# A change to a kernel

A Trainium2 kernel in Tile. Each change is traced through the code before it is run; then its result is given, and at the end why.

## The inputs

From the reference program:

~~~python
kernel_name = 'mk_gnn_preln_d1_gnn_r8_fca230'
_drawn_inputs = setup_inputs
def setup_inputs(seed: int=0):
    np.random.seed(seed)
    _w = jnp.asarray
    def _rec_inputs():
        import jax
        import jax.numpy as jnp
        _gk = jax.random.key(seed)
        x = -0.000202 + 1 * jax.random.normal(jax.random.fold_in(_gk, 1), (6250, 64), jnp.float32)
        _s = jax.random.randint(jax.random.fold_in(_gk, 2), (100000,), 0, 6250, jnp.int32)
        _d = jax.random.randint(jax.random.fold_in(_gk, 3), (100000,), 0, 6250, jnp.int32)
        _loop = jnp.arange(6250, dtype=jnp.int32)
        src = jnp.concatenate([_s, _d, _loop])
        dst = jnp.concatenate([_d, _s, _loop])
        _o = jnp.argsort(dst, stable=True)
        src = src[_o]
        dst = dst[_o]
        edge_attr_64 = -5.16925e-05 + 1.00005 * jax.random.normal(jax.random.fold_in(_gk, 11), (206250, 64), jnp.float32)
        return (x, src, dst, edge_attr_64)
    x, src, dst, edge_attr_64 = _rec_inputs()
    def _L0_gnn_setup():
        import jax, jax.numpy as jnp
        import numpy as np
        N_NODES = 12500
        N_EDGES = 200000
        D = 64
        key = jax.random.key(seed)
        ks = jax.random.split(key, 7)
        x = jax.random.normal(ks[0], (N_NODES, D), dtype=jnp.float32)
        edge_index = jax.random.randint(ks[1], (2, N_EDGES), 0, N_NODES, dtype=jnp.int64)
        edge_attr = jax.random.normal(ks[2], (N_EDGES, D), dtype=jnp.float32)
        s = 1.0 / np.sqrt(D)
        W1 = jax.random.normal(ks[3], (D, D), dtype=jnp.float32) * s
        b1 = jnp.zeros((D,), dtype=jnp.float32)
        W2 = jax.random.normal(ks[4], (D, D), dtype=jnp.float32) * s
        b2 = jnp.zeros((D,), dtype=jnp.float32)
        return {'x': x, 'edge_index': edge_index, 'edge_attr': edge_attr, 'W1': W1, 'b1': b1, 'W2': W2, 'b2': b2}
    _L0_gnn_all = _L0_gnn_setup()
    _L0_gnn_in = {k: v for k, v in _L0_gnn_all.items() if k in ('W1', 'b1', 'W2', 'b2')}
    del _L0_gnn_all
    return {'x': x, 'src': src, 'dst': dst, 'edge_attr_64': edge_attr_64, 'L0_gnn_W1': _L0_gnn_in['W1'], 'L0_gnn_b1': _L0_gnn_in['b1'], 'L0_gnn_W2': _L0_gnn_in['W2'], 'L0_gnn_b2': _L0_gnn_in['b2']}
def setup_inputs(seed=0):
    import zlib
    import numpy as np
    out = dict(_drawn_inputs(seed))
    spreads = {'L0_gnn_b1': (0.0, 0.8), 'L0_gnn_b2': (0.0, 0.8)}
    factors = {}
    for name, (base, spread) in spreads.items():
        noise = np.random.default_rng([zlib.crc32(name.encode()), seed]).standard_normal(out[name].shape)
        drawn = base * np.exp(spread * noise) if base else spread * noise
        out[name] = jnp.asarray(drawn.astype(out[name].dtype))
    for name, factor in factors.items():
        out[name] = (out[name] * factor).astype(out[name].dtype)
    return out
~~~

## The kernel

This version passes the check below. Parts that the changes do not touch are left out, as marked.

~~~python
from contextlib import ExitStack
import concourse.bass as bass
import concourse.tile as tile
from concourse import mybir
from concourse.bass import ds
from concourse.masks import make_identity
from concourse._compat import with_exitstack
F32 = mybir.dt.float32
I32 = mybir.dt.int32
I16 = mybir.dt.int16
BF16 = mybir.dt.bfloat16
F16 = mybir.dt.float16
AF = mybir.ActivationFunctionType
ALU = mybir.AluOpType
AX = mybir.AxisListType
DVE = mybir.EngineType.DVE
N, E, D = 6250, 206250, 64
P = 128
G = 6
GE = P * G
NG = E // GE
TE = E - NG * GE
TP, TG = 71, 6
assert TP * TG == TE
TJ = 3
TD = TJ * P - (TE - P)
C = NG * G
CT = TJ + 1
CP = C + G
W = 32
WB = 512
R = 4
NB = N // (P * R)
TN = N - NB * P * R
EPS = 1e-5
AB = 4
RV = 2
H = 3
PP, RR = 128, 49
NP = PP * RR
assert (PP - 1) * RR < N <= NP
LASTR = N - (PP - 1) * RR
PARTS, BB = 24, 2
S = 32
J = P // S
assert PARTS * BB == RR - 1 and PP == P and PARTS % J == 0
Q = PARTS * S // P
XH = 25
CUTS = [0, 13, 25, 37, 49]
assert CUTS[-1] == RR and XH in CUTS
RAW = 3
F0 = 5
SETS = 3
RG = 2 * SETS
HEAD, PAIR = 2 * RG - 1, 4 * RG - 3
SINGLES, DOUBLES = 3, 11
assert F0 + SINGLES * HEAD + DOUBLES * PAIR == NG + 1 and SETS == 3
GROUPS, RATES = [], []
g = F0
for h in range(SINGLES + 2 * DOUBLES):
    last = h >= SINGLES and (h - SINGLES) % 2
    GROUPS += [(g, g + 1), (g + 2,), (g + 3, g + 4)]
    g += 5
    GROUPS += [(g, g + 1), (g + 2,), (g + 3, g + 4)] if last else [(g, g + 1), (g + 2, g + 3), (g + 4, g + 5)]
    g += 5 if last else 6
    RATES += [4 if last else 5] * 2 * SETS
KS = len(GROUPS)
KD = KS // 2
WHOLE = [gs[0] for gs in GROUPS if len(gs) == 1]
NCH = KS // SETS
CC = SETS * 2 * H
BIAS, STEP, AMONG = 4096, 512, 1024
QW = Q // 2
PLACED = [0, 2, 6, 22, 38, NCH]
RING, AHEAD, EAS = 11, 9, 4
UP, FINE = 2.0 ** 12, 2.0 ** 11
HALF_LAST = 2.0 ** -24 * (1 + 2.0 ** -9)
NUDGE, ODD = 0.12 * 2.0 ** -12, 0.35 * 2.0 ** -12
CHECKS = [NG // 4, NG // 2, 3 * NG // 4, NG - 12]
READY = [min(NG, -(-E * P * R * (c + 1) // (N * GE)) + 1) for c in range(NB)]
# ... lines 81 to 95 left out
):
    nc = tc.nc
    ctx.enter_context(tc.manual_schedule())
    const = ctx.enter_context(tc.tile_pool(name="const", bufs=1))
    work = ctx.enter_context(tc.tile_pool(name="work", bufs=2))
    rank = ctx.enter_context(tc.tile_pool(name="rank", bufs=2))
    dram = ctx.enter_context(tc.tile_pool(name="dram", bufs=1, space=bass.MemoryType.DRAM))
    psum = ctx.enter_context(tc.tile_pool(name="psum", bufs=2, space=bass.MemoryType.PSUM))
    src_sb = const.tile([P, CP], I32, name="src_sb")
    dst_sb = const.tile([P, CP], I32, name="dst_sb")
    FIRST = (F0 + HEAD) * G
    nc.sync.dma_start(out=src_sb[:, :FIRST], in_=src_main[:, :FIRST])
    ln_stack = ExitStack()
    lnp = ln_stack.enter_context(tc.tile_pool(name="ln", bufs=2))
    assert (PP - 1) * RR + XH <= N
    xs = [lnp.tile([PP, n, D], F32, name=f"x{i}", bufs=1) for i, n in enumerate((XH, RR - XH))]
    def x_rows(r, n):
        i = r // XH
        return xs[i][:, r - i * XH:r - i * XH + n]
    eps_sb = const.tile([P, 1], F32, name="eps_sb")
    nc.vector.memset(eps_sb, EPS)
    def x_load(eng, p0, p1, r0, r1, n0):
        i = r0 // XH
        eng.dma_start(out=xs[i][p0:p1, r0 - i * XH:r1 - i * XH].rearrange("p r d -> p (r d)"),
                      in_=bass.AP(tensor=x.tensor, offset=x.offset + n0 * D,
                                  ap=[[RR * D, p1 - p0], [1, (r1 - r0) * D]]))
# ... lines 122 to 127 left out
    nc.sync.dma_start(out=dst_sb[:, :C], in_=dst_main)
    nc.sync.dma_start(out=src_sb[:, FIRST:C], in_=src_main[:, FIRST:])
    warm = const.tile([P, 1], F32, name="warm")
    nc.scalar.activation(warm, eps_sb, AF.Sqrt)
    def tail_load(t_sb, tail):
        flat = tail.rearrange("p j -> (p j)")
        nc.sync.dma_start(out=t_sb[:, CP - CT:CP - 1], in_=flat[:TJ * P].rearrange("(p j) -> p j", j=TJ))
        nc.sync.dma_start(out=t_sb[:, CP - 1:], in_=flat[TE - P:].rearrange("(p j) -> p j", j=1))
    nc.vector.memset(src_sb[:, C:CP - CT], 0.0)
    nc.vector.memset(dst_sb[:, C:CP - CT], 0.0)
    w1_sb = const.tile([P, D], F32, name="w1_sb")
    w2_sb = const.tile([P, D], F32, name="w2_sb")
    b1_sb = const.tile([P, 1], F32, name="b1_sb")
    b2_sb = const.tile([P, D], F32, name="b2_sb")
    ident = lnp.tile([P, P], F32, name="ident", bufs=1)
    make_identity(nc, ident)
    slots = const.tile([P, W], F32, name="slots")
    nc.gpsimd.iota(slots, pattern=[[1, W]], base=1, channel_multiplier=0,
                   allow_small_or_imprecise_dtypes=True)
    ones = const.tile([P, P], F32, name="ones")
    nc.vector.memset(ones, 1.0)
    from0 = const.tile([P, S, H], F16, name="from0")
    nc.gpsimd.iota(from0, pattern=[[1, S], [0, H]], base=AMONG, channel_multiplier=0, allow_small_or_imprecise_dtypes=True)
    ident_b = const.tile([P, P], BF16, name="ident_b")
    nc.vector.tensor_copy(ident_b, ident)
    from_b = const.tile([P, PARTS, H], F16, name="from_b")
    nc.gpsimd.iota(from_b, pattern=[[1, PARTS], [0, H]], base=BIAS // STEP, channel_multiplier=0,
                   allow_small_or_imprecise_dtypes=True)
    ident_h = const.tile([P, P], F16, name="ident_h")
    nc.vector.tensor_copy(ident_h, ident)
    ones_b = const.tile([P, P], F16, name="ones_b")
    nc.vector.memset(ones_b, 1.0)
    weigh_high = const.tile([P, P], F16, name="weigh_high")
    weigh_sign = const.tile([P, P], F16, name="weigh_sign")
    weigh_last = const.tile([P, P], F16, name="weigh_last")
    for t, by in ((weigh_high, FINE), (weigh_sign, 2 * FINE), (weigh_last, -FINE * HALF_LAST)):
        nc.vector.tensor_scalar_mul(t, ident, by)
    upper = const.tile([P, P], F16, name="upper")
    nc.gpsimd.affine_select(out=upper, in_=ones_b, compare_op=ALU.is_gt, fill=0.0, base=0,
                            pattern=[[1, P]], channel_multiplier=-1)
    nc.vector.scalar_tensor_tensor(upper, ident_h, float(AMONG), upper, op0=ALU.mult, op1=ALU.add)
    ids = const.tile([P, Q], F32, name="ids")
    for j in range(J):
        nc.gpsimd.iota(ids[j * S:(j + 1) * S], pattern=[[STEP * J, Q]], base=BIAS + STEP * j + AMONG,
                       channel_multiplier=1, allow_small_or_imprecise_dtypes=True)
    quarter = const.tile([P, 1], F32, name="quarter")
    for j in range(J):
        nc.vector.memset(quarter[j * S:(j + 1) * S], float(j))
    nodes_of = const.tile([P, BB + 1], F32, name="nodes_of")
    nc.gpsimd.iota(nodes_of, pattern=[[PP, BB + 1]], base=1, channel_multiplier=1, allow_small_or_imprecise_dtypes=True)
    hp = const.tile([PP, RR, 2, D], F16, name="hp")
    h_rows = dram.tile([NP, D], F32, name="h_rows")
    z = const.tile([P, N + W], F32, name="z")
    zero = const.tile([P, 1], F32, name="zero")
    nc.vector.memset(zero, 0.0)
    nc.vector.memset(z[:D, N:], 0.0)
    eas = [const.tile([P, 2, G, D], F32, name=f"ea{i}") for i in range(EAS)]
    xgs = [const.tile([P, 2, H, D], F32, name=f"xg{i}") for i in range(RING)]
    RAWS = (F0 + 1) // 2
    set_of = {g: (k, i) for k, gs in enumerate(GROUPS) for i, g in enumerate(gs)}
    set_of.update((g, (g // 2 - RAWS, g % 2)) for g in range(F0))
    def ring(ts, g):
        k, i = set_of[g]
        return ts[(k + RAWS) % len(ts)][:, i]
    raws = {}
    def rows_of(g):
        if g >= F0:
            return ring(xgs, g)
        if g not in raws:
            raws[g] = lnp.tile([P, G, D], F32, name="xr", bufs=F0)
        return raws[g]
    def attr_load(ea, g):
        if g < NG:
            nc.sync.dma_start(out=ea.rearrange("p j d -> p (j d)"),
                              in_=edge_attr[g * GE:(g + 1) * GE, :].rearrange("(p j) d -> p (j d)", j=G))
        else:
            nc.sync.dma_start(out=ea[:, G - CT:G - 1].rearrange("p j d -> p (j d)"),
                              in_=edge_attr[C * P:(C + TJ) * P, :].rearrange("(p j) d -> p (j d)", j=TJ))
            nc.sync.dma_start(out=ea[:, G - 1, :], in_=edge_attr[E - P:, :])
    beats, paces = [], []
    beat = mybir.DependencyInfo(mybir.DependencyClass.Sync, mybir.DependencyReason.ANTI)
    gathers = [0]
    def gather(xg, idx, n, rows, behind=()):
        for j in range(n):
            it = nc.gpsimd.indirect_dma_start(
                out=xg[:, j, :], out_offset=None, in_=rows[:, :],
                in_offset=bass.IndirectOffsetOnAxis(ap=idx[:, j:j + 1], axis=0))
            gathers[0] += 1
            if gathers[0] % 2 == 0:
                for _ in range(8):
                    nc.gpsimd.engine_nop()
            if j >= n - len(behind):
                tc.add_manual_dep(it.ins, behind[j - n + len(behind)].ins.name, beat, reason="pace")
    def first_col(g):
        return 0 if g < NG else G - CT
    def pool_cols(g):
        return G if g < F0 else 0 if g in WHOLE else G - H
    def fetch(g, behind=()):
        lo, hi = first_col(g), pool_cols(g)
        if hi:
            gather(rows_of(g)[:, lo:], src_sb[:, g * G + lo:g * G + hi], hi - lo, x if g < RAW else h_rows, behind[lo:])
    def load(g, behind=()):
        attr_load(ring(eas, g), g)
        fetch(g, behind)
    def attr_set(k):
        gs = GROUPS[k]
        if len(gs) == 2 and gs[1] < NG:
            g = gs[0]
            nc.sync.dma_start(out=eas[(k + RAWS) % EAS].rearrange("p g j d -> p g (j d)"),
                              in_=edge_attr[g * GE:(g + 2) * GE, :].rearrange("(g p j) d -> p g (j d)", g=2, j=G))
        else:
            for g in gs:
                attr_load(ring(eas, g), g)
    pending = [(g, j) for k in range(AHEAD, KS) for g in GROUPS[k] for j in range(first_col(g), pool_cols(g))]
    gates = [0, 0]
    def fetch_next(k, behind):
        rate = RATES[min(k + AHEAD, KS - 1)]
        gates[0] += rate
        if pending and gates[0] >= 5 * (gates[1] + 1):
            gates[1] += 1
            assert k < set_of[pending[0][0]][0] < k + RING
            g, j = pending.pop(0)
            gather(rows_of(g)[:, j:], src_sb[:, g * G + j:], 1, h_rows, [behind])
    for g in range(RAW):
        load(g)
    tail_load(dst_sb, dst_tail)
    tail_load(src_sb, src_tail)
    part = const.tile([P, NCH, CC], F16, name="part")
    node = const.tile([P, NCH, CC], F16, name="node")
    assert PARTS <= S
    assert 3 * CC * max(to - c for c, to in zip(PLACED, PLACED[1:])) <= 2 * WB
    def in_all(t, n):
        return t[:, :n].unsqueeze(1).to_broadcast([P, RG, n, H])
    def over(t, n):
        return t.rearrange("p (g j) -> p g j", j=H).unsqueeze(2).to_broadcast([P, RG, n, H])
    def stretches(t_sb, c0, c1):
        wide = c0 >= 2 * SINGLES
        n, size, chunks = ((c1 - c0) // 4, PAIR, 4) if wide else ((c1 - c0) // 2, HEAD, 2)
        assert n * chunks == c1 - c0 and (wide or c1 <= 2 * SINGLES)
        g0 = GROUPS[c0 * SETS][0]
        t = t_sb[:, g0 * G:(g0 + n * size) * G].rearrange("p (e g j) -> p e g j", g=size, j=G)
        parts = []
        for w in range(chunks):
            a = GROUPS[(c0 + w) * SETS][0] - g0
            if len(GROUPS[(c0 + w) * SETS + 1]) == 1:
                parts += [(t[:, :, a:a + 2, G - H:], w, slice(0, 2)),
                          (t[:, :, a + 2:a + 3].rearrange("p e o (g j) -> p e (o g) j", j=H), w, slice(2, 4)),
                          (t[:, :, a + 3:a + 5, G - H:], w, slice(4, RG))]
            else:
                parts += [(t[:, :, a:a + RG, G - H:], w, slice(0, RG))]
        return chunks, parts
    def places(c0, c1):
        n = c1 - c0
        held = [work.tile([P, WB], F32, name="ow").bitcast(I16) for _ in range(2)]
        def at(i):
            return held[i // 3][:, i % 3 * n * CC:][:, :n * CC].rearrange("p (c s) -> p c s", s=CC)
        own, off, row, second, third = at(0), at(1), at(3), at(4), at(5).bitcast(F16)
        chunks, parts = stretches(src_sb, c0, c1)
        for src, w, gs in parts:
            nc.vector.tensor_copy(own.rearrange("p c s -> p (c s)")
                                  .rearrange("p (e w g j) -> p e w g j", w=chunks, g=RG, j=H)[:, :, w, gs], src)
            yield
        nc.vector.tensor_scalar(row, own, 1.0 / RR, 0.5 / RR + 0.5, op0=ALU.mult, op1=ALU.add)
        yield
        nc.vector.scalar_tensor_tensor(off, row, float(-RR), own, op0=ALU.mult, op1=ALU.add)
        yield
        it = nc.vector.tensor_scalar(second, off, 1.0 / PARTS, (RR + 0.5) / PARTS - 0.5, op0=ALU.mult, op1=ALU.add)
        if c0 == 2:
            paces.append(it)
        yield
        nc.vector.scalar_tensor_tensor(node[:, c0:c1], second, float(PP), row, op0=ALU.mult, op1=ALU.add)
        yield
        nc.vector.tensor_scalar(third, second, float(BB), quarter[:, 0:1], op0=ALU.is_equal, op1=ALU.mult)
        yield
        nc.vector.scalar_tensor_tensor(off, second, float(-PARTS), off, op0=ALU.mult, op1=ALU.add)
        yield
        it = nc.vector.scalar_tensor_tensor(part[:, c0:c1], off, float(RR + BIAS // STEP), third, op0=ALU.add, op1=ALU.add)
        if c0 == 2:
            paces.append(it)
    spot_rows = dram.tile([NCH * CC, P], BF16, name="spot_rows")
    made = {}
    ats, marks, holds, ranks, spot_i = {}, {}, {}, {}, {}
    def rank_at(c):
        ats[c] = rank.tile([P, RG, PARTS, H], F16, name="at")
        nc.vector.tensor_tensor(ats[c], over(part[:, c], PARTS), in_all(from_b, PARTS), ALU.is_equal)
    def rank_count(c):
        ps = psum.tile([P, RG, PARTS, H], F32, name="rows", bufs=1)
        at = ats[c]
        nc.tensor.matmul(ps, upper, at, start=True, stop=False)
        for d in range(1, H):
            last = nc.tensor.matmul(ps[:, :, :, d:], ones_b, at[:, :, :, :H - d], start=False, stop=(d == H - 1))
        if c < 3:
            beats.append(last)
        made[c] = ps
    def rank_of(c):
        ranks[c] = rank.tile([P, CC], F16, name="rank_of")
        with nc.allow_low_precision("a rank and AMONG make a whole number below 2048"):
            nc.vector.tensor_reduce(ranks[c].rearrange("p (g j) -> p g j", j=H),
                                    made.pop(c).rearrange("p g m j -> p g j m"), AX.X, ALU.max)
        yield
        spot_i[c] = rank.tile([P, CC], I16, name="spot_i")
        it = nc.vector.scalar_tensor_tensor(spot_i[c], part[:, c], float(STEP), ranks[c], op0=ALU.mult, op1=ALU.add)
        if c == 0:
            paces.append(it)
    mark_rows = [const.tile([P, RG, S, H], F16, name=f"marks{i}") for i in range(2)]
    for t in mark_rows:
        nc.vector.memset(t, 0.0)
    def rank_marks(c):
        marks[c] = mark_rows[c % 2]
        nc.vector.tensor_tensor(marks[c][:, :, :PARTS], ats.pop(c), over(node[:, c], PARTS), ALU.mult)
    def rank_holds(c):
        holds[c] = rank.tile([P, RG, S, H], F16, name="holds", bufs=1)
        it = nc.vector.tensor_tensor(holds[c], over(ranks[c], S), in_all(from0, S), ALU.is_equal)
        if c == 0:
            paces.append(it)
    def rank_fits(c):
        rk = ranks.pop(c).rearrange("p (g j) -> p g j", j=H)
        pieces = ((0, 2, G - H), (2, 4, 0), (4, RG, G - H)) if len(GROUPS[c * SETS + 1]) == 1 else ((0, RG, G - H),)
        for u, to, c0 in pieces:
            g = GROUPS[c * SETS + u // 2][0]
            if c0:
                mine = slot[:, g * G:(g + to - u) * G].rearrange("p (g j) -> p g j", j=G)[:, :, c0:]
            else:
                mine = slot[:, g * G:(g + 1) * G].rearrange("p (g j) -> p g j", j=H)
            nc.vector.scalar_tensor_tensor(mine, rk[:, u:to], float(AMONG + S), mine, op0=ALU.is_lt, op1=ALU.mult)
            yield
    def rank_turn(c):
        turned = psum.tile([CC, P], BF16, name="rows", bufs=1)
        nc.tensor.transpose(turned, spot_i.pop(c).bitcast(BF16), ident_b)
        made[c] = turned
    def rank_turned(c):
        turned = made.pop(c)
        sp = rank.tile([CC, P], BF16, name="sp")
        nc.scalar.copy(sp, turned)
        nc.sync.dma_start(out=spot_rows[c * CC:(c + 1) * CC, :], in_=sp)
    lines = {}
    def source(c):
        n = RG // 2
        ps = psum.tile([n * S, 2, n * S], F32, name="rows", bufs=1)
        mk, oh = marks.pop(c), holds.pop(c)
        for u in range(2):
            for t in range(H):
                row = lambda a: a[:, u * n:(u + 1) * n, :, t].rearrange("p g s -> p (g s)")
                last = nc.tensor.matmul(ps[:, u], row(mk), row(oh), start=(t == 0), stop=(t == H - 1))
        if c < 2:
            beats.append(last)
        made[c] = ps
    def sourced(c):
        ps, n = made.pop(c), RG // 2
        col = rank.tile([PARTS, RG * S], I16, name="source")
        for i in range(n):
# ... lines 379 to 381 left out
        if not odd:
            lines[e] = dram.tile([SETS, PARTS, 4 * S], I16, name="source_row", bufs=3)
        u = odd * RG
        for to in (4, 6) if not odd else (8, 12):
            d, v, n = u // 4, u % 4 * S, (to - u) * S
            nc.sync.dma_start(out=lines[e][d, :, v:v + n], in_=col[:, (u - odd * RG) * S:][:, :n])
            u = to
    half_banks = [psum.tile([P, 512], F32, name=f"half{i}", bufs=1) for i in range(3)]
    pick_banks = [[psum.tile([P, 512], F32, name=f"pick{i}{j}", bufs=1) for j in range(2)] for i in range(2)]
# ... lines 391 to 393 left out
    def next_turn():
        turns_made[0] += 1
        return turns[turns_made[0] % 4]
    def ln_head(r, n):
        xv = x_rows(r, n)
        s = lnp.tile([PP, n], F32, name="ln_s")
        nc.vector.tensor_reduce(s, xv, AX.X, ALU.add)
        nc.vector.tensor_scalar_mul(s, s, 1.0 / D)
        nc.vector.tensor_tensor(xv, xv, s.unsqueeze(2).to_broadcast([PP, n, D]), ALU.subtract)
        sq = lnp.tile([PP, n, D], F32, name="ln_sq")
        nc.scalar.activation(sq, xv, AF.Square)
        return r, n, sq
    def ln_var(r, n, sq):
        v = lnp.tile([PP, n], F32, name="ln_v")
        nc.vector.tensor_reduce(v, sq, AX.X, ALU.add)
        nc.scalar.activation(v, v, AF.Sqrt, bias=eps_sb[:PP], scale=1.0 / D)
        return r, n, v
    def ln_rows(r, n, v):
        h = x_rows(r, n)
        nc.vector.reciprocal(v, v)
        nc.vector.tensor_scalar_mul(v, v, UP)
        nc.vector.scalar_tensor_tensor(h, h, 0.0, v.unsqueeze(2).to_broadcast([PP, n, D]),
                                       op0=ALU.max, op1=ALU.mult)
        nc.sync.dma_start(
            out=h_rows.rearrange("(p r) d -> p r d", r=RR)[:, r:r + n].rearrange("p r d -> p (r d)"),
            in_=h.rearrange("p r d -> p (r d)"),
        )
        return r, n, h
    turned_rows = []
    def ln_turn(r, m, h):
        for i in range(0, m, 4):
            n = min(4, m - i)
            pt = next_turn()[:D].rearrange("d (u p) -> d u p", u=4)
            for u in range(n):
                nc.tensor.transpose(pt[:, u, :], h[:, i + u, :], ident[:PP, :PP])
            turned_rows.append((pt, r + i, n))
    def ln_turned():
        zv = z[:D, :NP].rearrange("d (p r) -> d p r", r=RR)
        for pt, r, n in turned_rows:
            nc.scalar.activation(zv[:, :, r:r + n], pt[:, :n].rearrange("d u p -> d p u"), AF.Copy, scale=1.0 / UP)
        turned_rows.clear()
    def ln_parts(r, m, h):
        hi, lo = hp[:, r:r + m, 0], hp[:, r:r + m, 1]
        rest = lnp.tile([PP, m, D], F32, name="rest")
        sign = lnp.tile([PP, m, D], F16, name="sign")
        nc.scalar.copy(hi, h)
        nc.scalar.mul(rest, h, FINE)
        yield
        nc.vector.scalar_tensor_tensor(rest, hi, -FINE, rest, op0=ALU.mult, op1=ALU.add)
        nc.vector.scalar_tensor_tensor(lo, hi, NUDGE, rest, op0=ALU.mult, op1=ALU.add)
        yield
        nc.vector.tensor_tensor(rest, lo, rest, ALU.subtract)
        nc.vector.scalar_tensor_tensor(sign, hi, ODD, rest, op0=ALU.mult, op1=ALU.is_lt)
        yield
        nc.scalar.activation(sign, sign, AF.Copy, bias=1.0, scale=-2.0)
        yield
        nc.vector.tensor_tensor(hi, hi, sign, ALU.mult)
    def add_attr(y, xg, ea):
        nc.vector.scalar_tensor_tensor(y, xg, 1.0 / UP, ea, op0=ALU.mult, op1=ALU.add)
    def combine(xg, ea, n):
        add_attr(xg[:, :n], xg[:, :n], ea[:, :n])
        nc.scalar.activation(ea[:, :n], xg[:, :n], AF.Relu)
        return ea
    left = const.tile([P, CP], I16, name="left")
    flag = const.tile([1, 1], I32, name="flag")
    most = const.tile([P, len(CHECKS)], F32, name="most")
    def find_left(i):
# ... lines 461 to 465 left out
        nc.vector.scalar_tensor_tensor(lf, sl, float(W), lf, op0=ALU.is_gt, op1=ALU.add)
# ... lines 467 to 475 left out
        done = const.tile([1, NG + 1], F32, name="done")
        for c in range(-1, NB):
            to = READY[c + 1] + 1 if c + 1 < NB else NG + 1
            fr = READY[c] + 1 if c >= 0 else 0
            if fr < to:
                nc.vector.memset(done[:, fr:to], float(P * R * (c + 1)))
        nc.vector.tensor_tensor(done, base, done, ALU.is_lt)
        yield
        late = const.tile([1, 1], F32, name="late")
        nc.vector.tensor_reduce(late, done, AX.X, ALU.max)
        nc.vector.tensor_reduce(most[:, :1], most, AX.X, ALU.max)
        pf = psum.tile([P, R * D], F32, name="rows", bufs=1)
# ... lines 488 to 490 left out
    def starts_for(g):
        if 0 <= g <= NG and g not in starts:
            g -= g % RV
            n = min(RV, NG + 1 - g)
            _, vals = nc.values_load_multi_w_load_instructions(
                dst_sb[0:1, g * G:(g + n - 1) * G + 1:G], engines=(DVE,), min_val=0, max_val=N - 1,
                skip_runtime_bounds_check_because="dst holds numbers of nodes")
            for k, v in enumerate(vals):
                starts[g + k] = v
    backs, sources, spots, found, picked, halves = {}, {}, {}, {}, {}, [0]
    def source_load(d):
        sources[d] = rank.tile([P, PARTS * 4 * S], I16, name="sources", bufs=2)
        nc.sync.dma_start(out=sources[d], in_=lines[d // SETS][d % SETS].rearrange("(o m) s -> o (m s)", o=1)
                          .to_broadcast([P, PARTS * 4 * S]))
    def spot_load(d):
        spots[d] = rank.tile([P, 4 * H * P], BF16, name="spots", bufs=1)
        nc.sync.dma_start(out=spots[d], in_=spot_rows[d * 4 * H:(d + 1) * 4 * H, :]
                          .rearrange("(o t) s -> o (t s)", o=1).to_broadcast([P, 4 * H * P]))
    def find(d):
        found[d] = hot.tile([P, PARTS * BB + J, 4, S], F16, name="found")
        nc.vector.tensor_scalar(found[d][:, BB * PARTS:].rearrange("p m u s -> p (m u s)"),
                                sources[d][:, :J * 4 * S], nodes_of[:, BB:], None, op0=ALU.is_equal)
        yield
        for b in range(BB):
            for m in (0, PARTS // 2):
                nc.vector.tensor_scalar(
                    found[d][:, b * PARTS + m:b * PARTS + m + PARTS // 2].rearrange("p m u s -> p (m u s)"),
                    sources[d][:, m * 4 * S:(m + PARTS // 2) * 4 * S], nodes_of[:, b:b + 1], None, op0=ALU.is_equal)
                yield
        sources.pop(d)
    def back(d):
        backs[d] = hot.tile([P, QW, 2, 4 * H, P], F16, name="backs")
        for q in range(QW):
            for w in range(2):
                nc.vector.tensor_scalar(backs[d][:, q, w].rearrange("p t s -> p (t s)"), spots[d].bitcast(I16),
                                        ids[:, w * QW + q:w * QW + q + 1], None, op0=ALU.is_equal)
                yield
        spots.pop(d)
    across, turned = {}, {}
    def next_half():
        halves[0] += 1
        return half_banks[halves[0] % 3]
    def across_of(d, q):
# ... lines 534 to 537 left out
        for j in range(J):
            m = q * J + j
            for b in range(BB):
                last = nc.tensor.matmul(ps[:, j * P:(j + 1) * P], hp[:, b * PARTS + m].rearrange("p t d -> p (t d)"),
                                        found[d][:, b * PARTS + m].rearrange("p u s -> p (u s)"),
                                        start=(b == 0 and q > 0), stop=(b == BB - 1 and (q > 0 or j == J - 1)))
        beats.append(last)
        across[d, q] = hot.tile([P, 4, J, S], F16, name="across", bufs=3)
        nc.scalar.copy(across[d, q].rearrange("p u j s -> p j u s"), ps.rearrange("p (j u s) -> p j u s", j=J, u=4))
    def turn_of(d, q):
        ps, ac = next_half(), across.pop((d, q))
        for u in range(4):
            last = nc.tensor.matmul(ps[:, u * P:(u + 1) * P], ac[:, u].rearrange("p j s -> p (j s)"), ident_h,
                                    start=True, stop=True)
        turned[d, q] = ps
        return last
    def turn_out(d, q):
        if q == 0:
            picked[d] = hot.tile([P, Q, 4, 2 * D], F16, name="picked")
        nc.scalar.copy(picked[d][:, q].rearrange("p u d -> p (u d)"), turned.pop((d, q)))
    def pick(k, i, t):
        d, u = k // 2, k % 2 * 2 + i
        ps = pick_banks[k % 2][i][:, :2 * H * D].rearrange("p (w t d) -> p w t d", w=2, t=H)
        for q in range(Q):
            it = nc.tensor.matmul(ps[:, :, t], backs[d][:, q % QW, q // QW, u * H + t, :],
                                  picked[d][:, q, u].rearrange("p (w d) -> p w d", w=2), start=(q == 0), stop=(q == Q - 1))
            if (u * H + t) % 2 == q // QW and q % QW == QW - 1 and (u * H + t) % (2 * H) < 2 * H - 1:
                fetch_next(k, it)
    def norm_edges(xg):
        s = work.tile([P, G], F32, name="raw_s")
        nc.vector.tensor_reduce(s, xg, AX.X, ALU.add)
        nc.vector.tensor_scalar_mul(s, s, 1.0 / D)
        it = nc.vector.tensor_tensor(xg, xg, s.unsqueeze(2).to_broadcast([P, G, D]), ALU.subtract)
        paces.append(it)
        sq = lnp.tile([P, G, D], F32, name="raw_sq")
        nc.scalar.activation(sq, xg, AF.Square)
        fill()
        v = work.tile([P, G], F32, name="raw_v")
        paces.append(nc.vector.tensor_reduce(v, sq, AX.X, ALU.add))
        nc.scalar.activation(v, v, AF.Sqrt, bias=eps_sb, scale=1.0 / D)
        fill()
        nc.vector.reciprocal(v, v)
        it = nc.vector.scalar_tensor_tensor(xg, xg, 0.0, v.unsqueeze(2).to_broadcast([P, G, D]),
                                       op0=ALU.max, op1=ALU.mult)
        paces.append(it)
    aggs, hots, msgs = {}, {}, {}
    def sum_into_z(g):
        at = starts[g]
        nc.vector.tensor_tensor(z[:, ds(at, W)], z[:, ds(at, W)], aggs.pop(g), ALU.add)
    def one_hot(gs):
        n = len(gs) * G
        g = gs[0]
        if g < F0 - 1:
            oh = lnp.tile([P, G, W], F32, name="oh_raw", bufs=F0)
        else:
            oh = work.tile([P, 2 * G, W], F32, name="oh", bufs=2)
        mine = slots if g < F0 else slots_in[set_of[g][0] % 2]
        it = nc.vector.tensor_tensor(
            oh[:, :n], slot[:, g * G:g * G + n].unsqueeze(2).to_broadcast([P, n, W]),
            mine.unsqueeze(1).to_broadcast([P, n, W]), ALU.is_equal)
        if g < F0:
            paces.append(it)
        for i, g in enumerate(gs):
            hots[g] = oh[:, i * G:(i + 1) * G]
    def first_messages(g):
        ea, xg = ring(eas, g), rows_of(g)
        if g < RAW:
            norm_edges(xg)
            nc.vector.tensor_tensor(ea, ea, xg, ALU.add)
        else:
            add_attr(ea, xg, ea)
        nc.scalar.activation(ea, ea, AF.Relu)
        msgs[g] = ea
    fetched = {}
    def picks_of(k, i):
        return pick_banks[k % 2][i][:, :2 * H * D].rearrange("p (w s) -> p w s", w=2)
    def decode_parts(k, i):
        if i == 0:
            fetched[k] = (work.tile([P, 2, 2, H * D], F16, name="both", bufs=1),
                          work.tile([P, 2, H * D], F16, name="minus", bufs=1))
        both, minus = fetched[k]
        nc.scalar.copy(both[:, i], picks_of(k, i))
        nc.scalar.activation(minus[:, i], both[:, i, 0], AF.Relu, scale=-1.0)
    def decode_sum(k, i):
        both, minus = fetched[k]
        terms = (weigh_high, both[:, i, 0]), (ident_h, both[:, i, 1]), (weigh_sign, minus[:, i]), (weigh_last, minus[:, i])
        for j, (weights, rows) in enumerate(terms):
            nc.tensor.matmul(picks_of(k, i)[:, 0], weights, rows, start=(j == 0), stop=(j == len(terms) - 1))
    def decode(k):
        n = len(GROUPS[k])
        ea, xg = eas[(k + RAWS) % EAS][:, :n], xgs[(k + RAWS) % RING]
        to = ea[:, :, G - H:] if n == 2 else ea[:, 0].rearrange("p (i j) d -> p i j d", i=2)
        for i in range(2):
            one = to[:, i].rearrange("p j d -> p (j d)")
            nc.vector.scalar_tensor_tensor(one, picks_of(k, i)[:, 0], 1.0 / (UP * FINE), one, op0=ALU.mult, op1=ALU.add)
            yield
        if n == 2:
            nc.vector.scalar_tensor_tensor(ea[:, :, :G - H].rearrange("p g j d -> p g (j d)"), xg.rearrange("p g j d -> p g (j d)"),
                                           1.0 / UP, ea[:, :, :G - H].rearrange("p g j d -> p g (j d)"), op0=ALU.mult, op1=ALU.add)
            yield
    def messages(k):
        gs = GROUPS[k]
        msg = eas[(k + RAWS) % EAS][:, :len(gs)]
        nc.scalar.activation(msg, msg, AF.Relu)
        for i, g in enumerate(gs):
            msgs[g] = msg[:, i]
    def window_of(g):
        k, i = set_of[g]
        if k < -1:
            return pick_banks[1][i][:, 3 * P + (k + RAWS) * W:][:, :W]
        return pick_banks[k % 2][i][:, 3 * P:][:, :W]
    def window_sum(g):
        lo, oh, msg, pa = first_col(g), hots.pop(g), msgs.pop(g), window_of(g)
        for j in range(lo, G):
            i = (j - lo) % 2
            last = nc.tensor.matmul(pa[i * D:(i + 1) * D], msg[:, j, :], oh[:, j, :], start=(j < lo + 2), stop=(j >= G - 2))
        aggs[g] = pa
        return last
    xbs = {}
    def old_rows(c):
        n0 = c * P * R
        p, r = (P, R) if c < NB else (TN, 1)
        xb = work.tile([P, R, D], F32, name="xb")
        nc.sync.dma_start(out=xb[:p, :r].rearrange("p r d -> p (r d)"),
                          in_=x[n0:n0 + p * r, :].rearrange("(p r) d -> p (r d)", r=r))
        return xb
    def parts_of(c):
        if c < NB:
            return (slice(0, D), 0, P // 2, R), (slice(D, P), P // 2, P // 2, R)
        return ((slice(0, D), 0, TN, 1),)
    def hidden(c):
        p1 = psum.tile([P, P // 2 * R], F32, name="rows", bufs=1)
        xb = xbs.pop(c) if c in xbs else old_rows(c)
        h1 = work.tile([P, R, P // 2], F32, name="h1").rearrange("f r p -> f (r p)")
        for at, p0, p, r in parts_of(c):
            n0 = c * P * R + p0 * r
            nc.tensor.matmul(p1[at, :p * r], w1_sb, z[:, n0:n0 + p * r], start=True, stop=True)
        rows = slice(0, at.stop)
        nc.scalar.activation(h1[rows, :p * r].rearrange("d (r p) -> d r p", r=r),
                             p1[rows, :p * r].rearrange("d (p r) -> d r p", r=r), AF.Relu, bias=b1_sb[rows])
        return h1, xb
    def result(c, h1, xb, bank=None):
        p2 = psum.tile([P, R * D], F32, name="rows", bufs=1) if bank is None else bank[:, :R * D]
        for at, p0, p, r in parts_of(c):
            for k in range(r):
                nc.tensor.matmul(p2[p0:p0 + p, k * D:(k + 1) * D], h1[at, k * p:(k + 1) * p], w2_sb[at],
                                 start=True, stop=True)
        p = p0 + p
        o = work.tile([P, R, D], F32, name="o")
        nc.scalar.copy(o[:p, :r].rearrange("p r d -> p (r d)"), p2[:p, :r * D])
        return o, xb
    def base_rows(c, xb):
        p, r = (P, R) if c < NB else (TN, 1)
        nc.vector.tensor_tensor(xb[:p, :r], xb[:p, :r], b2_sb[:p].unsqueeze(1).to_broadcast([p, r, D]), ALU.add)
    def store(c, o, xb, queue=nc.sync):
        n0 = c * P * R
        p, r = (P, R) if c < NB else (TN, 1)
        nc.vector.tensor_tensor(o[:p, :r], o[:p, :r], xb[:p, :r], ALU.add)
        queue.dma_start(out=out[n0:n0 + p * r, :].rearrange("(p r) d -> p (r d)", r=r),
                        in_=o[:p, :r].rearrange("p r d -> p (r d)"))
    hid, res = {}, {}
    def blocks_behind(gs):
        for c in sorted(hid):
            res[c] = result(c, *hid.pop(c))
        for c in range(NB):
            if READY[c] in gs:
                hid[c] = hidden(c)
    def blocks_out():
        for c in sorted(res):
            if c not in ready:
                ready.add(c)
            else:
                base_rows(c, res[c][1])
                store(c, *res.pop(c))
    ready = set()
    def groups_of(k):
        if k >= 0:
            return GROUPS[k]
        return [g for g in range(F0) if set_of[g][0] == k]
    def chunk(i, then):
        if i % (2 * SETS) == 0 and 0 <= i // (2 * SETS) < NCH:
            then(i // (2 * SETS))
    def is_set(k):
        return 0 <= k < KS
    searches = []
    def sums(k):
        for g in groups_of(k):
            last = window_sum(g)
        beats.append(last)
    def adds(k):
        for g in groups_of(k):
            sum_into_z(g)
            yield
    def weave(*steps):
        steps = [step for step in steps if step is not None]
        while steps:
            steps = [step for step in steps if next(step, True) is None]
    def counting(k, *steps):
        for step in steps:
            c, r = divmod(k + COUNTED[step], SETS)
            if r == 0 and 0 <= c < NCH:
                weave(step(c))
    def counted_by_columns(k):
        for step in (rank_of, rank_at, rank_marks, rank_holds, rank_fits):
            c, r = divmod(k + COUNTED[step], SETS)
            if r == 0 and 0 <= c < NCH:
                yield from step(c) or (None,)
    COUNTED = {rank_at: 13, rank_count: 11, rank_of: 10, rank_turn: 9,
               rank_turned: 9, rank_marks: 9, rank_holds: 9, rank_fits: 9, source: 8, sourced: 8}
    def searching(u):
        for c, to in zip(PLACED[2:], PLACED[3:]):
            if u == max(0, 2 * RG * (c // 2) - 60):
                searches.append(places(c, to))
        for _ in range(2 if u < 2 * RG else 1):
            if searches and next(searches[0], True):
                searches.pop(0)
    def across_at(a):
        if a < KD * Q:
            across_of(*divmod(a, Q))
    def turn_at(a):
        if a < KD * Q:
            turn_of(*divmod(a, Q))
            turn_out(*divmod(a, Q))
    def banked_steps(k):
        if k:
            yield from decode(k - 1)
            one_hot(GROUPS[k - 1])
            yield
        if k > 1:
            yield from adds(k - 3)
    def other_steps(k):
        for g in groups_of(k - 2):
            starts_for(g)
        searching(2 * k)
        yield
        blocks_out()
        yield
        searching(2 * k + 1)
    def compares(k):
        d, odd = divmod(k, 2)
        if not odd and d + 2 < KD:
            yield from find(d + 2)
        if odd and d + 1 < KD:
            yield from back(d + 1)
# ... lines 782 to 785 left out
        for _ in range(3):
# ... lines 787 to 828 left out
    def fill():
        while split:
            if next(split[0], True) is None:
                return
            split.pop(0)
    slot = const.tile([P, CP], I16, name="slot")
    base = const.tile([1, NG + 1], F32, name="base")
    def bases():
        nc.vector.tensor_copy(dst_sb[0:1, C:C + 1], dst_sb[0:1, CP - CT:CP - CT + 1])
        nc.vector.tensor_copy(base, dst_sb[0:1, 0:C + 1:G])
        pb = psum.tile([P, P * R], F32, name="rows", bufs=1)
        nc.tensor.matmul(pb[:, :NG + 1], ones[0:1, :], base, start=True, stop=True)
        return pb
    def slots_of_edges(pb):
        it = nc.vector.scalar_tensor_tensor(
            slot[:, :C].rearrange("p (g j) -> p g j", j=G),
            dst_sb[:, :C].rearrange("p (g j) -> p g j", j=G), 1.0,
            pb[:, :NG].unsqueeze(2).to_broadcast([P, NG, G]), op0=ALU.add, op1=ALU.subtract)
        paces.append(it)
        nc.vector.scalar_tensor_tensor(
            slot[:, CP - CT:], dst_sb[:, CP - CT:], 1.0,
            pb[:, NG:NG + 1].to_broadcast([P, CT]), op0=ALU.add, op1=ALU.subtract)
        nc.vector.memset(slot[:TD, CP - 1:], 0.0)
        nc.vector.memset(slot[:, C:CP - CT], 1.0)
    for _ in places(0, 2):
        pass
    rank_at(0)
    quarters = list(zip(CUTS, CUTS[1:]))
    heads = [ln_head(r, to - r) for r, to in quarters[:2]]
    rows = []
    for r, to in quarters[2:]:
        v = ln_var(*heads.pop(0))
        heads.append(ln_head(r, to - r))
        rows.append(ln_rows(*v))
    for v in [ln_var(*heads.pop(0)) for _ in range(2)]:
# ... lines 864 to 876 left out
    nc.sync.dma_start(out=w1_sb[D:], in_=w1)
    for half_of in (slice(0, D), slice(D, P)):
        nc.sync.dma_start(out=w2_sb[half_of], in_=w2)
        nc.sync.dma_start(out=b1_sb[half_of], in_=b1.rearrange("(d o) -> d o", o=1))
    nc.sync.dma_start(out=b2_sb, in_=b2.rearrange("(o d) -> o d", o=1).to_broadcast([P, D]))
    for _ in places(2, PLACED[2]):
        pass
    slots_of_edges(pb)
    weave(rank_fits(0))
    load(RAW, paces[:1])
    source_load(0)
    spot_load(0)
    for g in range(F0):
# ... lines 890 to 910 left out
        ln_turned()
        if g < len(rows):
            ln_turn(*rows[g])
        if g >= 1:
            beats.append(window_sum(g - 1))
        if g == 0:
            load(4, paces[1:5])
        if g == 1:
            load(5, paces[5:8])
            load(6, paces[8:11])
        if g == 2:
            load(7)
            fetch(8, paces[11:14])
        if g == 3:
            fetch(9, paces[14:17])
            fetch(10, beats[-3:])
        if g == 4:
            for later in range(11, 21):
                fetch(later, beats[-3:])
    while split:
        fill()
    for step in (rank_of, rank_marks, rank_holds, rank_fits, rank_turn, rank_turned, source, sourced):
        weave(step(2))
    rank_at(3)
    rank_count(3)
    weave(rank_of(3))
    rank_at(4)
    ln_stack.close()
    hot = ctx.enter_context(tc.tile_pool(name="hot", bufs=2))
# ... lines 940 to 951 left out
    source_load(2)
    for to in slots_in:
        nc.vector.tensor_copy(to, slots)
    weave(adds(-3))
    weave(adds(-2))
    for k in range(KS):
        both_units(k)
    assert not searches and not pending
    any_left = nc.values_load(flag[0:1, 0:1], min_val=0, max_val=P * N)
    xbs[NB] = old_rows(NB)
    decode_sum(KS - 1, 0)
    decode_parts(KS - 1, 1)
    decode_sum(KS - 1, 1)
    decoded, summed = decode(KS - 1), adds(KS - 3)
    messages(KS - 2)
    one_hot(GROUPS[KS - 1])
    weave(decoded, summed)
    messages(KS - 1)
    for k in (KS - 2, KS - 1):
        for g in groups_of(k):
            starts_for(g)
    sums(KS - 2)
    weave(adds(KS - 2))
    sums(KS - 1)
    for g in range(KS - 4, KS - 1):
        behind.extend(groups_of(g))
    blocks_behind(behind)
    for c in sorted(res):
        base_rows(c, res[c][1])
        store(c, *res.pop(c))
    weave(adds(KS - 1))
    ends = dict(hid)
    for c in range(NB):
        if READY[c] in groups_of(KS - 1):
            ends[c] = hidden(c)
    ends[NB] = hidden(NB)
# ... lines 988 to 991 left out
    for c in sorted(res):
        store(c, *res[c], nc.scalar if c == NB else nc.sync)
    def all_windows(msg, lf, n):
        for w in range(0, N, WB):
            wn = min(WB, N - w)
            lw = work.tile([P, G], F32, name="lw")
            nc.vector.tensor_scalar(lw[:, :n], lf, float(w), None, op0=ALU.subtract)
            pw = psum.tile([D, WB], F32, name="rows", bufs=1)
            for j in range(n):
                ow = work.tile([P, WB], F32, name="ow")
                nc.vector.tensor_scalar(ow[:, :wn], wide[:, :wn], lw[:, j:j + 1], None, op0=ALU.is_equal)
                nc.tensor.matmul(pw[:, :wn], msg[:, j, :], ow[:, :wn], start=(j == 0), stop=(j == n - 1))
            nc.vector.tensor_tensor(z[:D, w:w + wn], z[:D, w:w + wn], pw[:, :wn], ALU.add)
    wide = hot.tile([P, PARTS * BB + J, 4, S], F16, name="found").rearrange("p m u s -> p (m u s)").bitcast(F32)[:, :WB]
    with tc.If(any_left > 0):
        nc.gpsimd.iota(wide, pattern=[[1, WB]], base=1, channel_multiplier=0, allow_small_or_imprecise_dtypes=True)
        with tc.For_i(0, NG, 1) as i:
            idx = work.tile([P, G], I32, name="idx")
            lf = work.tile([P, G], F32, name="lf")
            nc.vector.tensor_copy(idx, src_sb[:, ds(i * G, G)])
            nc.vector.tensor_copy(lf, left[:, ds(i * G, G)])
            ea = eas[0][:, 0]
# ... lines 1014 to 1018 left out
        ea = eas[0][:, 0]
        attr_load(ea, NG)
        xa = xgs[0].rearrange("p g j d -> p (g j) d")
        gather(xa[:, G - CT:], src_sb[:, CP - CT:], CT, h_rows)
        all_windows(combine(xa[:, G - CT:], ea[:, G - CT:], CT), left[:, CP - CT:], CT)
        for c in range(NB + 1):
# ... lines 1025 to 1027 left out
_OUTS = [((N, D), 'float32')]
def kernel(x, src, dst, edge_attr_64, L0_gnn_W1, L0_gnn_b1, L0_gnn_W2, L0_gnn_b2):
# ... lines 1030 to 1034 left out
    def groups(a):
        a = _np.asarray(a)
        main = a[:NG * GE].reshape(NG, P, G).transpose(1, 0, 2).reshape(P, NG * G)
        return main, a[NG * GE:].reshape(TP, TG)
# ... lines 1039 to 1046 left out
    for name, a in ins.items():
        a = _np.ascontiguousarray(a)
        arrays[f"in_{name}_dram"] = a
        args.append(nc.dram_tensor(f"in_{name}_dram", a.shape, _mybir.dt.from_np(a.dtype), kind="ExternalInput").ap())
    for i, (shape, dtype) in enumerate(_OUTS):
        dt = _mybir.dt.from_np(_np.dtype(dtype))
        args.append(nc.dram_tensor(f"out_{i}_dram", shape, dt, kind="ExternalOutput").ap())
# ... lines 1054 to 1059 left out
~~~

## The check

Each version is built for the chip and then run in the instruction-level simulator with its race detector on. The run must end, and the outputs must be finite and agree with the reference within bounds. A version can fail by a data race, a semaphore race, a deadlock, NaN or inf, wrong values, a read of memory that it has not written, or a refusal by the build. The simulator fills memory that was never written with NaN and refuses most reads of bytes that still belong to an earlier tile. Tile gives a tile its slot at its first write; tiles of one tag take their slots in the order in which the code first writes them, while other ready work may be reordered; a deadlock over slots is found when the kernel is built.

## Change 1, to the kernel above

~~~diff
--- before.py
+++ after.py
@@ -52,18 +52,8 @@
 F0 = 5
 SETS = 3
 RG = 2 * SETS
-HEAD, PAIR = 2 * RG - 1, 4 * RG - 3
-SINGLES, DOUBLES = 3, 11
-assert F0 + SINGLES * HEAD + DOUBLES * PAIR == NG + 1 and SETS == 3
-GROUPS, RATES = [], []
-g = F0
-for h in range(SINGLES + 2 * DOUBLES):
-    last = h >= SINGLES and (h - SINGLES) % 2
-    GROUPS += [(g, g + 1), (g + 2,), (g + 3, g + 4)]
-    g += 5
-    GROUPS += [(g, g + 1), (g + 2,), (g + 3, g + 4)] if last else [(g, g + 1), (g + 2, g + 3), (g + 4, g + 5)]
-    g += 5 if last else 6
-    RATES += [4 if last else 5] * 2 * SETS
+assert (NG + 1 - F0) % RG == 0 and SETS == 3
+GROUPS = [(g, g + 1) for g in range(F0, NG + 1, 2)]
 KS = len(GROUPS)
 KD = KS // 2
 WHOLE = [gs[0] for gs in GROUPS if len(gs) == 1]
@@ -103,7 +93,7 @@
     psum = ctx.enter_context(tc.tile_pool(name="psum", bufs=2, space=bass.MemoryType.PSUM))
     src_sb = const.tile([P, CP], I32, name="src_sb")
     dst_sb = const.tile([P, CP], I32, name="dst_sb")
-    FIRST = (F0 + HEAD) * G
+    FIRST = (F0 + 2 * RG) * G
     nc.sync.dma_start(out=src_sb[:, :FIRST], in_=src_main[:, :FIRST])
     ln_stack = ExitStack()
     lnp = ln_stack.enter_context(tc.tile_pool(name="ln", bufs=2))
@@ -221,7 +211,7 @@
     def first_col(g):
         return 0 if g < NG else G - CT
     def pool_cols(g):
-        return G if g < F0 else 0 if g in WHOLE else G - H
+        return G if g < F0 else G - H
     def fetch(g, behind=()):
         lo, hi = first_col(g), pool_cols(g)
         if hi:
@@ -239,12 +229,8 @@
             for g in gs:
                 attr_load(ring(eas, g), g)
     pending = [(g, j) for k in range(AHEAD, KS) for g in GROUPS[k] for j in range(first_col(g), pool_cols(g))]
-    gates = [0, 0]
     def fetch_next(k, behind):
-        rate = RATES[min(k + AHEAD, KS - 1)]
-        gates[0] += rate
-        if pending and gates[0] >= 5 * (gates[1] + 1):
-            gates[1] += 1
+        if pending:
             assert k < set_of[pending[0][0]][0] < k + RING
             g, j = pending.pop(0)
             gather(rows_of(g)[:, j:], src_sb[:, g * G + j:], 1, h_rows, [behind])
@@ -260,33 +246,16 @@
         return t[:, :n].unsqueeze(1).to_broadcast([P, RG, n, H])
     def over(t, n):
         return t.rearrange("p (g j) -> p g j", j=H).unsqueeze(2).to_broadcast([P, RG, n, H])
-    def stretches(t_sb, c0, c1):
-        wide = c0 >= 2 * SINGLES
-        n, size, chunks = ((c1 - c0) // 4, PAIR, 4) if wide else ((c1 - c0) // 2, HEAD, 2)
-        assert n * chunks == c1 - c0 and (wide or c1 <= 2 * SINGLES)
-        g0 = GROUPS[c0 * SETS][0]
-        t = t_sb[:, g0 * G:(g0 + n * size) * G].rearrange("p (e g j) -> p e g j", g=size, j=G)
-        parts = []
-        for w in range(chunks):
-            a = GROUPS[(c0 + w) * SETS][0] - g0
-            if len(GROUPS[(c0 + w) * SETS + 1]) == 1:
-                parts += [(t[:, :, a:a + 2, G - H:], w, slice(0, 2)),
-                          (t[:, :, a + 2:a + 3].rearrange("p e o (g j) -> p e (o g) j", j=H), w, slice(2, 4)),
-                          (t[:, :, a + 3:a + 5, G - H:], w, slice(4, RG))]
-            else:
-                parts += [(t[:, :, a:a + RG, G - H:], w, slice(0, RG))]
-        return chunks, parts
     def places(c0, c1):
         n = c1 - c0
         held = [work.tile([P, WB], F32, name="ow").bitcast(I16) for _ in range(2)]
         def at(i):
             return held[i // 3][:, i % 3 * n * CC:][:, :n * CC].rearrange("p (c s) -> p c s", s=CC)
         own, off, row, second, third = at(0), at(1), at(3), at(4), at(5).bitcast(F16)
-        chunks, parts = stretches(src_sb, c0, c1)
-        for src, w, gs in parts:
-            nc.vector.tensor_copy(own.rearrange("p c s -> p (c s)")
-                                  .rearrange("p (e w g j) -> p e w g j", w=chunks, g=RG, j=H)[:, :, w, gs], src)
-            yield
+        g0 = F0 + c0 * RG
+        nc.vector.tensor_copy(own.rearrange("p c (g j) -> p (c g) j", j=H),
+                              src_sb[:, g0 * G:(g0 + n * RG) * G].rearrange("p (g j) -> p g j", j=G)[:, :, G - H:])
+        yield
         nc.vector.tensor_scalar(row, own, 1.0 / RR, 0.5 / RR + 0.5, op0=ALU.mult, op1=ALU.add)
         yield
         nc.vector.scalar_tensor_tensor(off, row, float(-RR), own, op0=ALU.mult, op1=ALU.add)
@@ -342,15 +311,10 @@
             paces.append(it)
     def rank_fits(c):
         rk = ranks.pop(c).rearrange("p (g j) -> p g j", j=H)
-        pieces = ((0, 2, G - H), (2, 4, 0), (4, RG, G - H)) if len(GROUPS[c * SETS + 1]) == 1 else ((0, RG, G - H),)
-        for u, to, c0 in pieces:
-            g = GROUPS[c * SETS + u // 2][0]
-            if c0:
-                mine = slot[:, g * G:(g + to - u) * G].rearrange("p (g j) -> p g j", j=G)[:, :, c0:]
-            else:
-                mine = slot[:, g * G:(g + 1) * G].rearrange("p (g j) -> p g j", j=H)
-            nc.vector.scalar_tensor_tensor(mine, rk[:, u:to], float(AMONG + S), mine, op0=ALU.is_lt, op1=ALU.mult)
-            yield
+        g0 = F0 + c * RG
+        mine = slot[:, g0 * G:(g0 + RG) * G].rearrange("p (g j) -> p g j", j=G)[:, :, G - H:]
+        nc.vector.scalar_tensor_tensor(mine, rk, float(AMONG + S), mine, op0=ALU.is_lt, op1=ALU.mult)
+        yield
     def rank_turn(c):
         turned = psum.tile([CC, P], BF16, name="rows", bufs=1)
         nc.tensor.transpose(turned, spot_i.pop(c).bitcast(BF16), ident_b)
@@ -561,7 +525,7 @@
         for q in range(Q):
             it = nc.tensor.matmul(ps[:, :, t], backs[d][:, q % QW, q // QW, u * H + t, :],
                                   picked[d][:, q, u].rearrange("p (w d) -> p w d", w=2), start=(q == 0), stop=(q == Q - 1))
-            if (u * H + t) % 2 == q // QW and q % QW == QW - 1 and (u * H + t) % (2 * H) < 2 * H - 1:
+            if (u * H + t) % 2 == q // QW and q % QW == QW - 1:
                 fetch_next(k, it)
     def norm_edges(xg):
         s = work.tile([P, G], F32, name="raw_s")
~~~

### Trace

1. The hunks, in order.
- Constants: `GROUPS` becomes plain pairs from `F0`; `HEAD`, `PAIR`, `RATES`, `SINGLES`, `DOUBLES` go; `KS`, `KD`, `NCH`, `WHOLE`, `PLACED[-1]` follow.
- `FIRST`: the split of the two `src_sb` loads moves from (5+11)·6 = 96 to (5+12)·6 = 102.
- `pool_cols`: 3 gathered columns for every group from `F0` on.
- `fetch_next`: `gates` removed, each call pops `pending`; touches the `xgs` ring and its assert.
- `places`: `stretches` removed, one copy from `src_sb` into `own` (tag "ow").
- `rank_fits`: one op on `slot`.
- `pick`: the gate for `fetch_next` loses its third term.

2. Constants. E = 206250, GE = 768, NG = 268 (268·768 = 205824, TE = 426 = 71·6). NG + 1 = 269, C = 1608, CP = 1614.
Old assert: 5 + 3·11 + 11·21 = 5 + 33 + 231 = 269, as required. Old KS = 25·6 = 150, NCH = 50.
New assert: (269 − 5) % 6 = 264 % 6 = 0, holds. `GROUPS` = (5,6), (7,8), … (267,268): KS = 132, KD = 66, NCH = 44. `PLACED` = [0, 2, 6, 22, 38, 44], still rising. The widest span is 16: 3·18·16 = 864 ≤ 1024.
`part`, `node` and `spot_rows` shrink with NCH, so no space grows.

3. Are chunks consumed in pairs, so that NCH must be even? `sourced` uses `lines[e]` and `odd`; `source_load(d)` reads `lines[d // SETS][d % SETS]`. Last d = 65 gives `lines[21][2]`; 44 chunks make 22 pairs, e = 0..21. `spot_load(65)` reads rows 780..792 of `spot_rows`, which has 44·18 = 792 rows. Both ends land exactly. The lines of `sourced` that set `e`, `odd` are left out.

4. `FIRST`. `places(0, 2)` now reads columns 30 to (5+12)·6 = 102, all inside the first load. The second load `src_sb[:, FIRST:C]` covers 102..1608; no gap opens, and Tile orders each reader behind its DMA.

5. The new copy in `places`. Destination `own` = `at(0)`, a contiguous [P, n, 18] int16 view; `"p c (g j) -> p (c g) j"` with j = 3 gives [P, 6n, 3]; c steps 18 = 6·3, so the merge is legal. Source: [P, 6n, 6] cut to `[:, :, 3:]`, also [P, 6n, 3]. An int32 to int16 copy on VectorE, SBUF to SBUF, values below 6250, fits.
Runs: (0,2) groups 5..16; (6,22) g0 = 41, groups 41..136; (38,44) g0 = 233, end (233+36)·6 = 1614 = CP. The last group 268 takes columns 1611..1613, written by `tail_load` (`CP - CT:CP - 1` = 1610..1612, and 1613). Columns 1608..1609 are memset. Nothing unwritten is read, and nothing past the tile.

6. Does the order inside a chunk match `pick`? Chunk c holds sets 3c..3c+2, groups 5+6c..10+6c, as (g j). Row index in `spot_rows` is c·18 + gi·3 + j = (g − 5)·3 + j. `spot_load(d)` takes 12 rows from 12d, groups 5+4d..8+4d = sets 2d, 2d+1; `pick` uses u = k%2·2 + i, group 5 + 4d + u = `GROUPS[k][i]`. For k = 7, i = 1: d = 3, u = 3, group 20, and `GROUPS[7]` = (19, 20). The mapping agrees.

7. `rank_fits`. `mine` is [P, 6, 3] over the same groups as step 5, `rk` is [P, 6, 3]; both inputs start at partition 0. For c = 43: g0 = 263, end 269·6 = 1614. `slot` is written whole by `slots_of_edges` (`:C`, `CP - CT:`, memset of `C:CP - CT`), and `rank_fits(0)` follows it in the text. It remains a generator through its `yield`, as `weave` and `counted_by_columns` need.

8. Do the gates drain `pending`, and within the ring? `pending` covers k = 9..131: 123 sets · 6 = 738, less the tail group 268, where `range(2, 3)` gives one column instead of three: 736.
Gates per set: Q = 6, QW = 3. `q % QW == 2` gives q = 2 (q//QW = 0) or 5 (q//QW = 1); the parity test selects exactly one per `pick`. With i in 0..1 and t in 0..2, six calls a set; the removed term dropped index 5, leaving five, which matched the old rate 5 for 15 columns over 3 sets. The call sites in `both_units` are left out; the old count supports six picks a set.
Trip k = 0 pops set 9 whole (groups 23, 24); k = 60 pops set 69; k = 122 pops set 131's four columns, then `pending` is empty. Total gates 792 ≥ 736. The assert k < k+9 < k+11 holds each time, and `assert not pending` is met.

9. Does a gather overwrite a slot still unread? Set k+9 uses `xgs[(k+12) % 11]`, the slot of set k−2. `decode(k - 1)` sits in `banked_steps(k)`, so set k−2 is read in step k−1, earlier in the text than the gathers of step k; Tile draws the write-after-read edge. Each gather is read at `decode(k+9)`, ten steps on.

10. Are sets 0..8 fetched before the loop? Sets 0..8 are now groups 5..22. The printed prologue fetches 5, 6, 7 by `load`, 8, 9, 10 by `fetch`, then `range(11, 21)`, ending at group 20. In the passing code sets 0..8 were (5,6), (7), (8,9), (10,11), (12,13), (14,15), (16,17), (18), (19,20): exactly 5..20, and `pending` began at 21. The literal 21 is not changed by the diff. New set 7 = (19,20) and set 8 = (21,22); `pending` starts at set 9 = (23,24). No printed line gathers groups 21 and 22. Lines 890–910 and 940–951 are left out; in the passing code a fetch of 21 or 22 there would have doubled `pending`, and the diff does not alter them.

11. Who reads set 8's slot? `decode(8)` takes `xgs[(8+3) % 11]` = `xgs[0]` and reads it whole: `xg.rearrange("p g j d -> p g (j d)")`, since n = 2. Earlier writers of `xgs[0]`: `rows_of(g)` sends g < F0 to `raws`, not the ring; sets 0..7 use slots 3..10; set 19 maps to slot 22 % 11 = 0, popped at k = 10, after `decode(8)` in step 9. So `xgs[0]` is read before any write. As a tile with no write yet it holds unwritten bytes; these enter `ea[:, :, :3]`, the window matmul and `z`.

12. Attribute loads. `load(7)` and `fetch(8)`: set 1 is now (7,8), so group 8's attributes share `eas[0]` with group 7, and no printed `attr_load` covers group 8. Formerly set 2 = (8,9) was loaded whole, which points to `attr_set` starting at set 2 in left-out lines. `eas[0][:, 1]` then still holds group 1's messages at `decode(1)`: finite, wrong values at the output, if the unseen lines add nothing. `fetch(7)` now gathers where it gathered nothing; shapes fit.

13. Weighing. The build asserts hold (steps 2, 8). The stale attributes of step 12 raise no fault until outputs are compared. The read of never-written `xgs[0]` in `decode(8)` occurs on every schedule and earlier; it should be flagged as an unwritten read, with NaN as the next likeliest report. Forecast: failure by a read of unwritten memory.

Verdict before the run: it reads memory that it has not written, or goes out of bounds (chance of passing: 4 in 100).

### Result

The version read memory that it had not written, or went out of bounds.

~~~text
RuntimeError: Attempt to read data for sbuf tensor xg0_146 (id: 38) accessed memory that's uninitialized
~~~

## Trying a fix

Steps 10 and 11 found it: `xg0` is the slot of set 8, now groups 21 and 22, and `range(11, 21)` still stops at 20. The prologue must reach 22. Step 12's group 8 is the same slip: it needs its attributes beside group 7's.

~~~diff
--- before.py
+++ after.py
@@ -885,10 +885,10 @@
         if g == 2:
             load(7)
-            fetch(8, paces[11:14])
+            load(8, paces[11:14])
         if g == 3:
             fetch(9, paces[14:17])
             fetch(10, beats[-3:])
         if g == 4:
-            for later in range(11, 21):
+            for later in range(11, 23):
                 fetch(later, beats[-3:])
     while split:
~~~

The two added groups fill both halves of `xgs[0]` before `decode(8)`, and `pending` still starts at 23. Group 8's attributes go to `eas[0][:, 1]` after `window_sum(1)`, its last reader. No tile grows. The risk left is in unprinted lines: likely `attr_set` there starts at set 2, and some other count there may still follow the old sets. A pass is likelier than not. Chance of passing: 83 in 100.

The patched version passed the check.

The run confirms both edits together; the `load(8, ...)` edit was not run alone, and the need for it rests on the guess that unprinted lines load attributes from set 2 on. The patched version was not run on a chip. It cures the fault: the missing rows are now gathered, and the plain pairs stay whole. `load(7)` now gathers three columns with no pacing edge. The bound is still a literal, 23.

## Why change 1 failed

The rule comes from the code: every set below `AHEAD` must have its `pool_cols` columns gathered by the prologue, because `pending` starts at `range(AHEAD, KS)`. Before the change `GROUPS[9]` was (21, 22), so `pending` took over exactly where the literal 21 stopped.

A chip would be harmed too: 128·3·2 = 768 edges would add leftover SBUF bytes in place of their source rows (not run).

The trace in hindsight. Steps 10 and 11 decided it. Step 1 slipped: "3 gathered columns for every group from `F0` on" fails for group 268, which has one, as step 8 counts. Step 7 also slipped: `weave` and `counted_by_columns` do not need a generator, since `weave` drops a `None` step and `counted_by_columns` writes `step(c) or (None,)`. Steps 3 and 8 rested on left-out lines of `sourced` and `both_units`; the patched version, which leaves those lines alone, passed. Step 10 did not rule out that left-out lines fetch 21 or 22; the message settles that `xg0` was not written whole before it was read. Step 12 guessed that `attr_set` starts at set 2; the patched version passed with `load(8, ...)`, which fits the guess but does not prove it. Step 13's doubt between an unwritten read and NaN is settled for the unwritten read.

To carry over. When a change regroups the work items of a pipelined loop, recompute every literal bound in the prologue against the index where the steady-state queue starts, and confirm that each ring slot has a writer before its first reader.
